# A change to a kernel

A Trainium2 kernel in raw Bass for eight cores. Each change is traced through the code before it is run; then its result is given, and at the end why.

## The inputs

From the reference program:

~~~python
kernel_name = 'mk_conv_seq_d4_conv_nchw16_3e5210'
~~~

The reference program's inputs, by name, type and shape, before any split over the cores:

~~~text
x: float32 [8, 16, 512, 512]
L0_conv_w1: float32 [16, 16, 3, 3]
L0_conv_b1: float32 [16]
L0_conv_w2: float32 [16, 16, 3, 3]
L0_conv_b2: float32 [16]
L1_conv_w1: float32 [16, 16, 3, 3]
L1_conv_b1: float32 [16]
L1_conv_w2: float32 [16, 16, 3, 3]
L1_conv_b2: float32 [16]
L2_conv_w1: float32 [16, 16, 3, 3]
L2_conv_b1: float32 [16]
L2_conv_w2: float32 [16, 16, 3, 3]
L2_conv_b2: float32 [16]
L3_conv_W1: float32 [1, 32]
L3_conv_b1: float32 [32]
L3_conv_W2: float32 [32, 16]
L3_conv_b2: float32 [16]
L3_conv_c: float32 []
L3_conv_L_multiplier: float32 []
L3_conv_init_L: float32 []
~~~

## The kernel

This version passes the check below.

~~~python
from contextlib import ExitStack
import numpy as np
import concourse.bass as bass
from concourse import mybir
ALU = mybir.AluOpType
ACT = mybir.ActivationFunctionType
F32 = mybir.dt.float32
CORES = 8
P = 128
IMAGES, CH, ROWS, COLS = 8, 16, 512, 512
Q = 32
HALF = 64
STEPS = 32
CONVS = 6
HIDDEN = 32
EPS = 1e-6
WIDTH = COLS + 2
PLANE = COLS // 2
TILES = 4
SHARED = (2, 4)
TURNED = (0, 0, 1, 1, 0, 0, 1)
NEAR = (3, 3, 3, 2, 3, 2)
FAR = (5, 3, 5, 2, 5, 2)
SUMS = 3
PAIR_SUMS = 2
NEAR_SUMS = {2: 2, 4: 2}
LATE = STEPS - 3
LAG = (2.5, 2.5, 2.5, 2.5, 2.5)
X_LAG = 1.3
def late(L, k):
    return L == 5 and k >= LATE
def order():
    done, ended, jobs, now = [0] * CONVS, {}, [], 0.0
    while len(jobs) < CONVS * STEPS:
        best = None
        for c in range(CONVS):
            k, L = done[c], c + 1
            if k == STEPS or (c and done[c - 1] <= min(k + 1, STEPS - 1)):
                continue
            if late(L, k):
                if done[1] < STEPS:
                    continue
            elif L < CONVS and (k >= done[L] + NEAR[L] or k >= done[L] + FAR[L]):
                continue
            if L < CONVS and L % 2 == 0 and k >= done[L + 1] + FAR[L]:
                continue
            if c == 0 and k >= done[1] + FAR[0]:
                continue
            ready = ended[c - 1, min(k + 1, STEPS - 1)] + LAG[c - 1] if c else X_LAG * k
            if best is None or (max(ready, now), -c) < best[:2]:
                best = (max(ready, now), -c, c, k)
        start, _, c, k = best
        now = start + (0.83 if c in SHARED else 1.0) + (0.33 if c == CONVS - 1 else 0.0)
        ended[c, k] = now
        done[c] += 1
        jobs.append((c, k))
    return jobs
JOBS = order()
TURN = {job: j for j, job in enumerate(JOBS)}
WHOLE = 25
def whole(L, k):
    return TURN[L - 1, k] < WHOLE
SHARED_TURNS = {job: n for n, job in enumerate(job for job in JOBS if job[0] in SHARED)}
WARMING = 4
REACH = 256 + 4 * (STEPS - 1) + 2
TABLE = REACH + COLS
SMALL = (("conv_bias", CONVS), ("w1", 1), ("b1", 1), ("out_bias", 1), ("scalars", 3))
LARGE = (("row_index", TILES * STEPS), ("w2", Q), ("distance", TABLE))
def parity(L, f):
    return (f + TURNED[L]) % 2
def seam(c, k, h, f):
    L, t = c + 1, parity(c + 1, f)
    if (h, f // 2) == (0, 0):
        first = 4 * k + 2 * t - 6 + L
        return first == -1 if L % 2 else first in (-2, 0)
    return L == CONVS and (h, f // 2, k, t) == (1, 1, STEPS - 1, 1)
def conv_kernel(nc, x, weights, small, large, out):
    with ExitStack() as ctx:
        def sb(name, shape, dt=F32):
            return ctx.enter_context(nc.sbuf_tensor(name, shape, dt))
        def sem(name):
            return ctx.enter_context(nc.semaphore(name))
        w_sb = [sb(f"w{c}", [P, 5 if c in SHARED else 3, 2, 2, Q]) for c in range(CONVS)]
        small_sb = sb("small_sb", [P, sum(n for _, n in SMALL)])
        large_sb = sb("large_sb", [P, sum(n for _, n in LARGE)])
        parts = {}
        for held, names in ((small_sb, SMALL), (large_sb, LARGE)):
            at = 0
            for name, n in names:
                parts[name] = held[:, at:at + n]
                at += n
        bias_sb, w1, b1, out_bias, scalars = (parts[n] for n, _ in SMALL)
        row_sb, w2, dist_sb = (parts[n] for n, _ in LARGE)
        nears = [sb(f"near{L}", [P, NEAR[L], 2, WIDTH]) for L in range(CONVS)]
        fars = [sb(f"far{L}", [P, FAR[L], 2, WIDTH]) for L in range(CONVS)]
        near_sums = {L: sb(f"near_sums{L}", [P, NEAR_SUMS[L], 2, PLANE]) for L in SHARED}
        far_sums = {L: sb(f"far_sums{L}", [P, PAIR_SUMS, 2, PLANE]) for L in SHARED}
        shared_sb = sb("shared_sb", [P, 2, 2, PLANE])
        hidden = sb("hidden", [P, 2, TILES, COLS])
        magnitude = sb("magnitude", [P, 4])
        final_bias = sb("final_bias", [P, 1])
        kept = [None] + [nc.dram_tensor(f"kept{L}", (2, Q, 2, WIDTH), F32, kind="Internal").ap() for L in range(1, CONVS)]
        ps = ctx.enter_context(nc.psum_tensor("ps", [P, 8, COLS], F32))
        small_in, large_in = sem("small_in"), sem("large_in")
        weights_in = [sem(f"weights_in{c}") for c in range(CONVS)]
        x_near_in = [sem(f"x_near_in{i}") for i in range(NEAR[0])]
        x_far_in = [sem(f"x_far_in{i}") for i in range(FAR[0])]
        zeros_made, padded = sem("zeros_made"), sem("padded")
        prep_v, prep_a = sem("prep_v"), sem("prep_a")
        final_bias_made = sem("final_bias_made")
        hidden_made, hidden_read = sem("hidden_made"), sem("hidden_read")
        conv_done = [sem(f"conv_done{c}") for c in range(CONVS)]
        near_made = [None] + [sem(f"near_made{L}") for L in range(1, CONVS + 1)]
        next_in = [None] + [[sem(f"next_in{L}_{i}") for i in range(FAR[L] + (3 if L == 5 else 0))] for L in range(1, CONVS)]
        weights_made = {c: sem(f"weights_made{c}") for c in SHARED}
        near_sums_made = {c: sem(f"near_sums_made{c}") for c in SHARED}
        far_sums_made = {c: sem(f"far_sums_made{c}") for c in SHARED}
        shared_done, shared_read = sem("shared_done"), sem("shared_read")
        added = {c: sem(f"added{c}") for c in SHARED}
        next_pool = [None] + [sem(f"next_pool{L}") for L in range(1, CONVS)]
        kept_in = [None] + [sem(f"kept_in{L}") for L in range(1, CONVS)]
        out_stored = [sem(f"out_stored{i}") for i in range(FAR[4])]
        block = ctx.enter_context(nc.Block())
        def half(h):
            return slice(HALF * h, HALF * (h + 1))
        def quad(q):
            return slice(Q * q, Q * (q + 1))
        def near(L, k):
            return nears[1][:, k - LATE, :, :] if late(L, k) else nears[L][:, k % NEAR[L], :, :]
        def far(L, k):
            return fars[1][:, k - LATE, :, :] if late(L, k) else fars[L][:, k % FAR[L], :, :]
        def sums(j):
            at = 2 * (j % SUMS)
            return ps[:, at:at + 2, :]
        def far_round(L, k):
            return (FAR[L] + k - LATE, 0) if late(L, k) else (k % FAR[L], k // FAR[L])
        def next_done(L, k):
            slot, round = far_round(L, k)
            return next_in[L][slot], 33 * round + 33
        def wait_slot(engine, L, k):
            if whole(L, k):
                slot, round = far_round(L, k)
                engine.wait_ge(next_in[L][slot], 33 * round + 32)
            else:
                wait_free(engine, L, k)
        def wait_near_free(engine, L, k):
            if late(L, k):
                engine.wait_ge(conv_done[1], STEPS)
            elif k >= NEAR[L]:
                engine.wait_ge(conv_done[L], k - NEAR[L] + 1)
        def wait_free(engine, L, k):
            if late(L, k):
                engine.wait_ge(conv_done[1], STEPS)
            elif k >= FAR[L]:
                engine.wait_ge(conv_done[L], k - FAR[L] + 1)
                if L % 2 == 0:
                    engine.wait_ge(near_made[L + 2], k - FAR[L] + 1)
                if L == 4:
                    engine.wait_ge(out_stored[k % FAR[4]], 16 * (k // FAR[4]))
        shared = ps[:, 2 * SUMS:2 * SUMS + 2, 0:PLANE]
        def by_parity(L, slot):
            if L in SHARED:
                return slot.rearrange("p s (o n) -> p s o n", o=2)[:, :, :, 0:PLANE]
            return slot[:, :, 1:COLS + 1].rearrange("p s (n o) -> p s o n", o=2)
        def sums_by_parity(j, c):
            if c in SHARED:
                return sums(j).rearrange("p s (o n) -> p s o n", o=2)
            return sums(j).rearrange("p s (n o) -> p s o n", o=2)
        @block.sync
        def _(sp):
            def load_near(k):
                sp.dma_start(near(0, k), x[k, 0]).then_inc(x_near_in[k % NEAR[0]], 16)
            def load_far(k):
                sp.dma_start(far(0, k), x[k, 1]).then_inc(x_far_in[k % FAR[0]], 16)
            def load_weights(c):
                sp.dma_start(w_sb[c][:, 0:3, :, :, :], weights[:, c]).then_inc(weights_in[c], 16)
            def complete_last(L):
                k = STEPS - 1
                wait_free(sp, L, k)
                sp.wait_ge(kept_in[L], 48 if L % 2 else 64)
                for i, q in enumerate((quad(TURNED[L]), quad(2 + TURNED[L]))):
                    sp.dma_start(far(L, k)[q, :, :], kept[L][i]).then_inc(next_in[L][far_round(L, k)[0]], 16)
            def hand_over(L, k):
                sp.wait_ge(near_made[L], k + 1)
                wait_free(sp, L, k)
                for q in (quad(1 - TURNED[L]), quad(3 - TURNED[L])):
                    sp.dma_start(far(L, k)[q, :, :], near(L, k)[q, :, :]).then_inc(next_in[L][far_round(L, k)[0]], 16)
            def keep(L):
                src, dst = near(L, 0), kept[L]
                low, high = quad(TURNED[L]), quad(2 + TURNED[L])
                sp.wait_ge(near_made[L], 1)
                if L % 2 == 0:
                    for i, (q, other) in enumerate(((low, high), (high, low))):
                        sp.dma_start(dst[i, :, 0, :], src[q, 1, :]).then_inc(kept_in[L], 16)
                        sp.dma_start(dst[i, :, 1, :], src[other, 0, :]).then_inc(kept_in[L], 16)
                else:
                    sp.dma_start(dst[0], src[high, :, :]).then_inc(kept_in[L], 16)
                    sp.dma_start(dst[1, :, 0, :], src[low, 1, :]).then_inc(kept_in[L], 16)
                    sp.dma_start(dst[1, :, 1, :], src[low, 0, :]).then_inc(kept_in[L], 16)
            for k in range(3):
                if k < NEAR[0]:
                    load_near(k)
                load_far(k)
            load_weights(1)
            load_far(3)
            sp.wait_ge(padded, 1)
            for c, k in JOBS:
                L = c + 1
                if c == 0 and k + NEAR[0] < STEPS:
                    sp.wait_ge(conv_done[0], k + 1)
                    if 0 in SHARED:
                        sp.wait_ge(near_sums_made[0], k + 1)
                    load_near(k + NEAR[0])
                if c == 0 and k == 0:
                    for slot in range(4, FAR[0]):
                        load_far(slot)
                elif c == 0 and k < 3:
                    load_weights(k + 1)
                elif c == 1 and k == 1:
                    sp.dma_start(large_sb[:, :], large).then_inc(large_in, 16)
                elif c == 1 and 2 <= k < 4:
                    load_weights(k + 2)
                if L < CONVS and k == 0:
                    keep(L)
                if c == 1 and k + FAR[0] < STEPS:
                    sp.wait_ge(conv_done[0], k + 1)
                    sp.wait_ge(near_made[2], k + 1)
                    if 0 in SHARED:
                        sp.wait_ge(far_sums_made[0], k + 1)
                    load_far(k + FAR[0])
                if L < CONVS and k == STEPS - 1:
                    complete_last(L)
                if L < CONVS and k < STEPS - 1 and not whole(L, k):
                    hand_over(L, k)
                if L == CONVS and k < STEPS - 1:
                    sp.wait_ge(near_made[L], k + 1)
                    sp.dma_start(out[k], far(4, k)).then_inc(out_stored[k % FAR[4]], 16)
                elif L == CONVS:
                    for strip in range(2):
                        sp.wait_ge(near_made[L], k + 1 + strip)
                        sp.dma_start(out[k, :, strip, :], far(4, k)[:, strip, :]).then_inc(out_stored[k % FAR[4]], 16)
            for i in range(FAR[4]):
                last = 16 if i == (STEPS - 1) % FAR[4] else 0
                sp.wait_ge(out_stored[i], 16 * ((STEPS - 1 - i) // FAR[4] + 1) + last)
        @block.tensor
        def _(pe):
            def position(k, to):
                pe.wait_ge(hidden_made, k + 1)
                for f in range(TILES):
                    for h in range(2):
                        mm = pe.matmul(to[quad(f), h, :], w2[half(h), :], hidden[half(h), k % 2, f, :],
                                       start=True, stop=False)
                mm.then_inc(hidden_read, 1)
            def wait_near(c, k):
                if c == 0:
                    pe.wait_ge(x_near_in[k % NEAR[0]], 16 * (k // NEAR[0] + 1))
                else:
                    pe.wait_ge(near_made[c], k + 1)
            def wait_far(c, k):
                if c == 0:
                    pe.wait_ge(x_far_in[k % FAR[0]], 16 * (k // FAR[0] + 1))
                else:
                    pe.wait_ge(*next_done(c, k))
                    if k < STEPS - 1:
                        pe.wait_ge(next_pool[c], k + 1)
            def wait_banks(j, c, k):
                if j >= SUMS:
                    before, at = JOBS[j - SUMS]
                    if before in SHARED:
                        pe.wait_ge(added[before], at + 1)
                    else:
                        pe.wait_ge(near_made[before + 1], at + 1)
                if c in SHARED and SHARED_TURNS[c, k] > 0:
                    pe.wait_ge(shared_read, SHARED_TURNS[c, k])
            def columns(c):
                if c not in SHARED:
                    return [(i, i, 0, COLS, i == 0, i == 2) for i in range(3)]
                return [(0, PLANE, 0, PLANE, True, False), (3, PLANE + 1, 0, PLANE, False, True), None,
                        (4, 0, PLANE, PLANE, True, False), (2, 1, PLANE, PLANE, False, True)]
            def conv(j, c, k):
                to, L = sums(j), c + 1
                if k == 0:
                    pe.wait_ge(weights_in[c], 16)
                    if c in SHARED:
                        pe.wait_ge(weights_made[c], 1)
                wait_banks(j, c, k)
                if L == CONVS:
                    position(k, to)
                for n, step in enumerate(columns(c)):
                    for t in range(2):
                        if n == 0:
                            (wait_far if t else wait_near)(c, k)
                        if step is None:
                            pe.wait_ge(far_sums_made[c] if t else near_sums_made[c], k + 1)
                            src = far_sums[c][:, k % PAIR_SUMS, :, :] if t else near_sums[c][:, k % NEAR_SUMS[c], :, :]
                            i, first, at, count, start, stop = 1, 0, 0, PLANE, True, True
                        else:
                            src = far(c, k) if t else near(c, k)
                            i, first, at, count, start, stop = step
                        for f in range(TILES):
                            if parity(L, f) != t:
                                continue
                            for h in range(2):
                                end = 1 if seam(c, k, h, f) else 0
                                tile = shared[quad(f), h, :] if step is None else to[quad(f), h, at:at + count]
                                mm = pe.matmul(tile, w_sb[c][half(h), i, t, end, :],
                                               src[half(h), f // 2, first:first + count],
                                               start=start and L < CONVS, stop=stop)
                    if step is None:
                        mm.then_inc(shared_done, 1)
                mm.then_inc(conv_done[c], 1)
            pe.wait_ge(zeros_made, 1)
            for _ in range(WARMING):
                for f in range(TILES):
                    for h in range(2):
                        pe.matmul(ps[quad(f), 6 + h, :], hidden[half(h), 0, 0, 0:Q], hidden[half(h), 0, 0, :], start=True, stop=True)
            pe.wait_ge(padded, 1)
            for j, (c, k) in enumerate(JOBS):
                conv(j, c, k)
        @block.gpsimd
        def _(pool):
            def pair_sums(L, src, to):
                both = by_parity(L, src)
                return nc.gpsimd.tensor_tensor(to, both[:, :, 0, :], both[:, :, 1, :], ALU.add)
            def input_sums(k):
                if k >= NEAR_SUMS[0]:
                    pool.wait_ge(conv_done[0], k - NEAR_SUMS[0] + 1)
                pool.wait_ge(x_near_in[k % NEAR[0]], 16 * (k // NEAR[0] + 1))
                pair_sums(0, near(0, k), near_sums[0][:, k % NEAR_SUMS[0], :, :]).then_inc(near_sums_made[0], 1)
                if k >= PAIR_SUMS:
                    pool.wait_ge(conv_done[0], k - PAIR_SUMS + 1)
                pool.wait_ge(x_far_in[k % FAR[0]], 16 * (k // FAR[0] + 1))
                pair_sums(0, far(0, k), far_sums[0][:, k % PAIR_SUMS, :, :]).then_inc(far_sums_made[0], 1)
            def hand_on(L, k):
                wait_slot(pool, L, k)
                pool.wait_ge(near_made[L], k + 2)
                q = quad(2 + TURNED[L])
                nc.gpsimd.tensor_copy(out=far(L, k)[q, :, :], in_=near(L, k + 1)[q, :, :]).then_inc(
                    next_pool[L], 1)
            def first_sums(L, k):
                pool.wait_ge(near_made[L], k + 1)
                if k >= NEAR_SUMS[L]:
                    pool.wait_ge(conv_done[L], k - NEAR_SUMS[L] + 1)
                pair_sums(L, near(L, k), near_sums[L][:, k % NEAR_SUMS[L], :, :]).then_inc(near_sums_made[L], 1)
            def second_sums(L, k):
                pool.wait_ge(*next_done(L, k))
                if k >= PAIR_SUMS:
                    pool.wait_ge(conv_done[L], k - PAIR_SUMS + 1)
                pair_sums(L, far(L, k), far_sums[L][:, k % PAIR_SUMS, :, :]).then_inc(far_sums_made[L], 1)
            for L in range(CONVS):
                at = slice(PLANE, WIDTH, PLANE + 1) if L in SHARED else slice(0, WIDTH, WIDTH - 1)
                if L > 0:
                    nc.gpsimd.memset(nears[L][:, :, :, at], 0.0)
                    last = nc.gpsimd.memset(fars[L][:, :, :, at], 0.0)
            last.then_inc(padded, 1)
            pool.wait_ge(padded, 1)
            before = padded, 1
            if 0 in SHARED:
                input_sums(0)
                before = far_sums_made[0], 1
            for c, k in JOBS:
                L = c + 1
                if c == 0 and 0 in SHARED and k + 1 < STEPS:
                    pool.wait_ge(*before)
                    input_sums(k + 1)
                    before = far_sums_made[0], k + 2
                if L in SHARED and k > 0:
                    pool.wait_ge(*before)
                    first_sums(L, k - 1)
                    before = near_sums_made[L], k
                if L < CONVS and k > 0:
                    pool.wait_ge(*before)
                    hand_on(L, k - 1)
                    before = next_pool[L], k
                if L in SHARED and k > 0:
                    pool.wait_ge(*before)
                    second_sums(L, k - 1)
                    before = far_sums_made[L], k
                if L in SHARED and k == STEPS - 1:
                    first_sums(L, k)
                    second_sums(L, k)
                    before = far_sums_made[L], k + 1
        @block.scalar
        def _(act):
            def prepare():
                act.wait_ge(prep_v, 5)
                nc.scalar.activation(dist_sb, dist_sb, ACT.Ln, bias=1.0).then_inc(prep_a, 1)
                nc.scalar.activation(row_sb, row_sb, ACT.Ln, bias=1.0).then_inc(prep_a, 1)
            def hidden_rows(k):
                if k < 2:
                    act.wait_ge(prep_v, 8)
                    act.wait_ge(prep_a, 2)
                else:
                    act.wait_ge(hidden_read, k - 1)
                for f in range(TILES):
                    row = 256 * (f // 2) + 4 * k + 2 * parity(CONVS, f)
                    width = COLS if k < 2 else min(COLS, row + P + 2)
                    at, which = REACH - row, f * STEPS + k
                    made = nc.scalar.activation(hidden[:, k % 2, f, 0:width], dist_sb[:, at:at + width], ACT.Relu,
                                                bias=b1, scale=row_sb[:, which:which + 1])
                made.then_inc(hidden_made, 1)
            def read_shared(c, k):
                n = SHARED_TURNS[c, k]
                act.wait_ge(shared_done, n + 1)
                if n >= 2:
                    before, at = list(SHARED_TURNS)[n - 2]
                    act.wait_ge(added[before], at + 1)
                nc.scalar.activation(shared_sb[:, n % 2, :, :], shared, ACT.Identity,
                                     bias=bias_sb[:, c:c + 1]).then_inc(shared_read, 1)
            def relu_level(j, c, k):
                L = c + 1
                to = near(L, k)[:, :, 1:COLS + 1]
                if c in SHARED:
                    read_shared(c, k)
                    act.wait_ge(added[c], k + 1)
                    nc.scalar.activation(to, to, ACT.Relu).then_inc(near_made[L], 1)
                else:
                    act.wait_ge(conv_done[c], k + 1)
                    wait_near_free(act, L, k)
                    if k == NEAR[L]:
                        act.wait_ge(kept_in[L], 48)
                    nc.scalar.activation(to, sums(j), ACT.Relu, bias=bias_sb[:, c:c + 1]).then_inc(near_made[L], 1)
                if k > 0:
                    hand_on(L, k - 1)
                if k == STEPS - 1:
                    wait_free(act, L, k)
                    act.wait_ge(near_made[L], k + 1)
                    for q in (quad(1 - TURNED[L]), quad(3 - TURNED[L])):
                        made = nc.scalar.activation(far(L, k)[q, :, :], near(L, k)[q, :, :], ACT.Copy)
                    made.then_inc(next_in[L][far_round(L, k)[0]], 1)
                elif whole(L, k):
                    wait_free(act, L, k)
                    act.wait_ge(near_made[L], k + 1)
                    nc.scalar.activation(far(L, k), near(L, k), ACT.Copy).then_inc(next_in[L][far_round(L, k)[0]], 32)
            def hand_on(L, k):
                wait_slot(act, L, k)
                act.wait_ge(near_made[L], k + 2)
                q = quad(TURNED[L])
                nc.scalar.activation(far(L, k)[q, :, :], near(L, k + 1)[q, :, :], ACT.Copy).then_inc(
                    next_in[L][far_round(L, k)[0]], 1)
            act.dma_start(w_sb[0][:, 0:3, :, :, :], weights[:, 0]).then_inc(weights_in[0], 16)
            act.dma_start(small_sb[:, :], small).then_inc(small_in, 16)
            act.wait_ge(zeros_made, 1)
            nc.scalar.activation(magnitude[:, 3:4], hidden[:, 0, 0, 0:1], ACT.Ln, bias=1.0)
            act.wait_ge(small_in, 16)
            act.wait_ge(padded, 1)
            for j, (c, k) in enumerate(JOBS):
                if c % 2 == 0:
                    relu_level(j, c, k)
                if (c, k) == (3, 1):
                    prepare()
                if (c, k) == (4, 1):
                    hidden_rows(0)
                    hidden_rows(1)
                if c == 5 and k + 2 < STEPS:
                    hidden_rows(k + 2)
        @block.vector
        def _(dve):
            def prepare():
                dve.wait_ge(large_in, 16)
                product, abs_c, threshold = magnitude[:, 0:1], magnitude[:, 1:2], magnitude[:, 2:3]
                nc.vector.tensor_tensor(product, scalars[:, 1:2], scalars[:, 2:3], ALU.mult).then_inc(prep_v, 1)
                nc.vector.scalar_tensor_tensor(out=abs_c, in0=scalars[:, 0:1], scalar=-1.0, in1=scalars[:, 0:1],
                                               op0=ALU.mult, op1=ALU.max).then_inc(prep_v, 1)
                dve.wait_ge(prep_v, 2)
                nc.vector.scalar_tensor_tensor(out=threshold, in0=product, scalar=-1.0, in1=product,
                                               op0=ALU.mult, op1=ALU.max).then_inc(prep_v, 1)
                nc.vector.tensor_scalar(dist_sb, dist_sb, abs_c, None, ALU.mult).then_inc(prep_v, 1)
                dve.wait_ge(prep_v, 3)
                nc.vector.tensor_scalar(row_sb, row_sb, threshold, abs_c, ALU.max, ALU.mult).then_inc(prep_v, 1)
            def prepare_rows():
                dve.wait_ge(prep_a, 2)
                nc.vector.tensor_scalar(row_sb, row_sb, EPS, None, ALU.add).then_inc(prep_v, 1)
                dve.wait_ge(prep_v, 6)
                nc.vector.reciprocal(row_sb, row_sb).then_inc(prep_v, 1)
                dve.wait_ge(prep_v, 7)
                nc.vector.tensor_scalar(row_sb, row_sb, w1, None, ALU.mult).then_inc(prep_v, 1)
            def weight_sums(c):
                dve.wait_ge(weights_in[c], 16)
                a_b_c = w_sb[c].rearrange("p i t e n -> p i (t e n)")
                nc.vector.tensor_tensor(a_b_c[:, 3, :], a_b_c[:, 2, :], a_b_c[:, 1, :], ALU.subtract)
                nc.vector.tensor_tensor(a_b_c[:, 4, :], a_b_c[:, 0, :], a_b_c[:, 1, :],
                                        ALU.subtract).then_inc(weights_made[c], 1)
            def add_shared(j, c, k):
                L = c + 1
                dve.wait_ge(conv_done[c], k + 1)
                wait_near_free(dve, L, k)
                if k == NEAR[L]:
                    dve.wait_ge(kept_in[L], 48)
                dve.wait_ge(shared_read, SHARED_TURNS[c, k] + 1)
                both = shared_sb[:, SHARED_TURNS[c, k] % 2, :, :].unsqueeze(2).broadcast_to((P, 2, 2, PLANE))
                nc.vector.tensor_tensor(by_parity(L, near(L, k)), sums_by_parity(j, c), both,
                                        ALU.add).then_inc(added[c], 1)
            def residual_level(j, c, k):
                L = c + 1
                dve.wait_ge(conv_done[c], k + 1)
                if L == 2:
                    dve.wait_ge(x_far_in[k % FAR[0]], 16 * (k // FAR[0] + 1))
                else:
                    dve.wait_ge(*next_done(L - 2, k))
                    if k < STEPS - 1:
                        dve.wait_ge(next_pool[L - 2], k + 1)
                if L < CONVS:
                    wait_near_free(dve, L, k)
                    if k == NEAR[L]:
                        dve.wait_ge(kept_in[L], 64)
                else:
                    dve.wait_ge(conv_done[4], k + 1)
                old = by_parity(L - 2, far(L - 2, k))
                to = old if L == CONVS else by_parity(L, near(L, k))
                bias = final_bias[:, 0:1] if L == CONVS else bias_sb[:, c:c + 1]
                for strip in range(2):
                    part = nc.vector.scalar_tensor_tensor(
                        out=to[:, strip, :, :], in0=sums_by_parity(j, c)[:, strip, :, :], scalar=bias,
                        in1=old[:, strip, :, :], op0=ALU.add, op1=ALU.add)
                    if strip or (L == CONVS and k == STEPS - 1):
                        part.then_inc(near_made[L], 1)
                if L == CONVS:
                    return
                if k > 0:
                    hand_on(L, k - 1)
                if k == STEPS - 1:
                    wait_free(dve, L, k)
                    dve.wait_ge(near_made[L], k + 1)
                    for q in (quad(1 - TURNED[L]), quad(3 - TURNED[L])):
                        made = nc.vector.tensor_copy(out=far(L, k)[q, :, :], in_=near(L, k)[q, :, :])
                    made.then_inc(next_in[L][far_round(L, k)[0]], 1)
                elif whole(L, k):
                    wait_free(dve, L, k)
                    dve.wait_ge(near_made[L], k + 1)
                    nc.vector.tensor_copy(out=far(L, k), in_=near(L, k)).then_inc(next_in[L][far_round(L, k)[0]], 32)
            def hand_on(L, k):
                wait_slot(dve, L, k)
                dve.wait_ge(near_made[L], k + 2)
                q = quad(TURNED[L])
                nc.vector.tensor_copy(out=far(L, k)[q, :, :], in_=near(L, k + 1)[q, :, :]).then_inc(
                    next_in[L][far_round(L, k)[0]], 1)
            nc.vector.memset(hidden[:, 0, 0, :], 0.0).then_inc(zeros_made, 1)
            if 0 in SHARED:
                weight_sums(0)
            dve.wait_ge(small_in, 16)
            nc.vector.tensor_tensor(final_bias[:, :], bias_sb[:, 5:6], out_bias, ALU.add).then_inc(final_bias_made, 1)
            dve.wait_ge(padded, 1)
            dve.wait_ge(final_bias_made, 1)
            for j, (c, k) in enumerate(JOBS):
                if c % 2:
                    residual_level(j, c, k)
                elif c in SHARED:
                    add_shared(j, c, k)
                if (c, k) == (2, 2):
                    prepare()
                if (c, k) == (4, 0):
                    prepare_rows()
                if k == 0 and c + 1 in SHARED:
                    weight_sums(c + 1)
def tiles_of(w, c):
    w = np.transpose(w, (2, 3, 1, 0))
    L = c + 1
    pairs = np.zeros((2, 2, CH, 2, 2, 3, 2, CH), w.dtype)
    for shift in range(3):
        for pair, row_in, row_out, dy in ((0, 0, 0, 0), (0, 1, 0, 1), (0, 1, 1, 0),
                                          (1, 0, 0, 2), (1, 0, 1, 1), (1, 1, 1, 2)):
            pairs[pair, row_in, :, :, :, shift, row_out, :] = w[dy, shift][:, None, None, :]
    if L % 2:
        pairs[0, 1, :, :, 1, :, 1, :] = 0
        pairs[1, 0, :, :, 1, :, 0, :] = 0
    else:
        begins = (3 - L // 2) % 2
        pairs[0, 0, :, begins, 1, :, 0, :] = 0
        pairs[1, 1, :, 1 - begins, 1, :, 1, :] = 0
    quads = np.empty_like(pairs)
    for t in range(2):
        for pair in range(2):
            quads[(t + pair + TURNED[c]) % 2, :, :, t] = pairs[pair, :, :, t]
    return np.tile(quads.reshape(HALF, 2, 2, 3, Q).transpose(0, 3, 1, 2, 4), (2, 1, 1, 1, 1))
def kernel(**inputs):
    import concourse.bacc as bacc
    from concourse.bass_utils import run_bass_kernel_spmd
    a = {k: np.asarray(v) for k, v in inputs.items()}
    f32 = np.float32
    def placed(L):
        return np.arange(COLS) % 2 * (PLANE + 1) + np.arange(COLS) // 2 if L in SHARED else np.arange(COLS) + 1
    def tiled(v):
        def pairs(first):
            return np.roll(v, -first, 1).reshape(CH, 2, 2, STEPS, 2, 2, COLS).transpose(3, 1, 4, 5, 0, 2, 6)
        near = pairs(-6)
        far = np.array(near)
        far[:, :, 0] = pairs(-2)[:, :, 0]
        tiles = np.zeros((STEPS, 2, P, 2, WIDTH), v.dtype)
        for i, level in enumerate((near, far)):
            tiles[:, i, :, :, placed(0)] = level.reshape(STEPS, P, 2, COLS).transpose(3, 0, 1, 2)
        return tiles
    convs = [(a[f"L{n}_conv_w{i}"], a[f"L{n}_conv_b{i}"]) for n in range(3) for i in (1, 2)]
    w2 = np.zeros((2, 2, HIDDEN, 2, CH), f32)
    for e in range(2):
        w2[:, e, :, e, :] = a["L3_conv_W2"]
    group = P * np.arange(2)[:, None] + np.arange(2)
    distance = np.maximum(REACH + group.reshape(4, 1) - np.arange(TABLE), 0)
    f, k = np.arange(TILES)[:, None], np.arange(STEPS)
    rows = (256 * (f // 2) + 4 * k + 2 * parity(CONVS, f)).reshape(1, -1) + group.reshape(4, 1)
    constants = {
        "conv_bias": np.stack([np.tile(b, 8) for _, b in convs], 1),
        "w1": np.tile(a["L3_conv_W1"].reshape(HIDDEN), 4),
        "b1": np.tile(a["L3_conv_b1"], 4),
        "out_bias": np.tile(a["L3_conv_b2"], 8),
        "scalars": np.tile(np.stack([a["L3_conv_c"], a["L3_conv_L_multiplier"], a["L3_conv_init_L"]]), P),
        "row_index": np.repeat(rows.astype(f32), Q, 0),
        "w2": w2,
        "distance": np.repeat(distance.astype(f32), Q, 0),
    }
    shared = {
        "weights": np.stack([tiles_of(w, c) for c, (w, _) in enumerate(convs)], 1),
        "small": np.concatenate([constants[n].reshape(P, -1) for n, _ in SMALL], 1),
        "large": np.concatenate([constants[n].reshape(P, -1) for n, _ in LARGE], 1),
    }
    shared = {name: np.ascontiguousarray(v) for name, v in shared.items()}
    in_maps = [{"x": tiled(a["x"][n]), **shared} for n in range(CORES)]
    nc = bacc.Bacc("TRN2", target_bir_lowering=False, num_devices=1)
    aps = {name: nc.dram_tensor(name, v.shape, mybir.dt.from_np(v.dtype), kind="ExternalInput").ap()
           for name, v in in_maps[0].items()}
    out = nc.dram_tensor("out", (STEPS, P, 2, WIDTH), F32, kind="ExternalOutput").ap()
    conv_kernel(nc, out=out, **aps)
    results = run_bass_kernel_spmd(nc, in_maps, core_ids=list(range(CORES))).results
    images = [np.asarray(r["out"])[:, :, :, placed(4)].reshape(STEPS, 2, 2, 2, CH, 2, COLS)[:, :, ::-1 if TURNED[CONVS] else 1]
              .transpose(4, 1, 5, 0, 2, 3, 6).reshape(CH, ROWS, COLS) for r in results]
    return np.stack(images)
~~~

## The check

Each version is built for the chip and then run in the instruction-level simulator with its race detector on. The run must end, and the outputs must be finite and agree with the reference within bounds. A version can fail by a data race, a semaphore race, a deadlock, NaN or inf, wrong values, a read of memory that it has not written, or a refusal by the build. The simulator fills memory that was never written with NaN and refuses most reads of bytes that still belong to an earlier tile. The race detector takes semaphore waits and drains, with what follows from them, as order. Queue order serves between TensorE's matmuls and transposes, except in the row-tile case below; on another engine it does not order a compute instruction's write after an earlier compute instruction's read, whatever the distance. It also counts as data races, when nothing orders them, two engines on one PSUM bank and 32-partition quadrant, reads included; two matmuls from different row tiles of one tiling mode into one bank and quadrant; and two Pool instructions in which different Q7 cores both read or both write the same 16 partitions, the cores being counted from each operand's start partition. A wait on an engine's compute instruction covers its earlier compute instructions. Most reads of SBUF or PSUM bytes last written under another tensor's name are refused, padding included.

## Change 1, to the kernel above

~~~diff
--- before.py
+++ after.py
@@ -156,7 +156,7 @@
                 if L % 2 == 0:
                     engine.wait_ge(near_made[L + 2], k - FAR[L] + 1)
                 if L == 4:
-                    engine.wait_ge(out_stored[k % FAR[4]], 16 * (k // FAR[4]))
+                    engine.wait_ge(out_stored[k % FAR[4]], 32 * (k // FAR[4]))
         shared = ps[:, 2 * SUMS:2 * SUMS + 2, 0:PLANE]
         def by_parity(L, slot):
             if L in SHARED:
@@ -232,16 +232,12 @@
                     complete_last(L)
                 if L < CONVS and k < STEPS - 1 and not whole(L, k):
                     hand_over(L, k)
-                if L == CONVS and k < STEPS - 1:
-                    sp.wait_ge(near_made[L], k + 1)
-                    sp.dma_start(out[k], far(4, k)).then_inc(out_stored[k % FAR[4]], 16)
-                elif L == CONVS:
+                if L == CONVS:
                     for strip in range(2):
-                        sp.wait_ge(near_made[L], k + 1 + strip)
+                        sp.wait_ge(near_made[L], 2 * k + 1 + strip)
                         sp.dma_start(out[k, :, strip, :], far(4, k)[:, strip, :]).then_inc(out_stored[k % FAR[4]], 16)
             for i in range(FAR[4]):
-                last = 16 if i == (STEPS - 1) % FAR[4] else 0
-                sp.wait_ge(out_stored[i], 16 * ((STEPS - 1 - i) // FAR[4] + 1) + last)
+                sp.wait_ge(out_stored[i], 32 * ((STEPS - 1 - i) // FAR[4] + 1))
         @block.tensor
         def _(pe):
             def position(k, to):
@@ -513,7 +509,7 @@
                     part = nc.vector.scalar_tensor_tensor(
                         out=to[:, strip, :, :], in0=sums_by_parity(j, c)[:, strip, :, :], scalar=bias,
                         in1=old[:, strip, :, :], op0=ALU.add, op1=ALU.add)
-                    if strip or (L == CONVS and k == STEPS - 1):
+                    if strip or L == CONVS:
                         part.then_inc(near_made[L], 1)
                 if L == CONVS:
                     return
~~~

### Trace

1. The diff, hunk by hunk.
 - `wait_free`, `L == 4`: the threshold on `out_stored[k % FAR[4]]` goes from 16 to 32 per round. It touches the five slots of `fars[4]`.
 - sync queue, `L == CONVS`: every k now stores two strips, waiting for `near_made[6]` at `2 * k + 1 + strip`. The tail wait becomes 32 per use of a slot. It touches `out`, `far(4, k)` and `out_stored`.
 - vector queue, `residual_level`: for L = 6 both strips of every k increment `near_made[6]`. Before, only strip 1 did, plus strip 0 at k = 31. The instructions read PSUM banks 2*(j%3) and 2*(j%3)+1.

2. `near_made[6]` by hand. Strip 0 of k = 0 brings it to 1 and strip 1 to 2. For k = 15 the values are 31 and 32, and for k = 31 they are 63 and 64. The stores wait for 1 and 2, 31 and 32, 63 and 64, so each store follows its own strip. Strip 0's store reads `[:, 0, :]` while the vector queue may be writing strip 1, which is a disjoint range. The increments come from one engine in a strict FIFO. The store waits agree with the new counts.

3. `out_stored` by hand, with FAR[4] = 5. Slot 0 holds k = 0, 5, ..., 30, seven uses, and the tail wait is 32*(31//5+1) = 224. Slot 1 holds k = 1, ..., 31, also seven, giving 224. Slot 2 holds six, and 32*(29//5+1) = 192. In flight together are two DMAs of 16 on one semaphore. The Trainium skill page on DMA warns that intermediate values do not tell which DMA landed. Does any wait use 16 modulo 32? All are multiples of 32, so both strips must have landed. The next round cannot add early either, since its stores need data written after the slot was freed. The semaphore holds.

4. Operands of the new stores: `out[k, :, strip, :]` is [128, 514] and `far(4, k)[:, strip, :]` is [128, 514], both F32. The passing code already uses this form at k = 31. The borders of the fars were zeroed by Pool before `padded`, and the level copies also carry them. Nothing is unwritten.

5. Next, every other wait on `near_made[6]`. Because its unit changed from one to two per step, each needs a look. The first is in `wait_free`: `engine.wait_ge(near_made[L + 2], k - FAR[L] + 1)` with L = 4. For k = 5 the threshold is 1, now reached after strip 0 of step 0 alone. Can a slot be overwritten while strip 1 still works on it? The next line waits for `out_stored[0] >= 32`, and strip 1's store was issued only after `near_made[6] >= 2`. For k = 20 it waits for 128, four uses of slot 0, the last being k = 15, whose second store followed value 32. For k = 30 it waits for 192, six uses, the last k = 25. This weakened wait is closed by the output semaphore.

6. The second reader is in the tensor queue, `wait_banks`:
 `before, at = JOBS[j - SUMS]` and, as 5 is not in SHARED, `pe.wait_ge(near_made[before + 1], at + 1)`.
 The diff does not touch it. For at = 0 it waits for 1, which is now strip 0 of step 0. That instruction reads bank 2*(j%3) only, as `sums_by_parity(j, c)[:, strip, :, :]` selects one bank. Strip 1 reads the second bank and is not covered. For at = 1 the threshold is 2, which step 0 alone satisfies. For at = 15 it is 16, reached after step 7. For at = 27 it is 28, reached after step 13. From at = 1 on, the wait says nothing about step `at` itself.

7. What does the tensor queue then write? `to = sums(j)`, the same pair of banks as job j-3, over all four quads and both h. Its first matmuls write `to[quad(f), h, ...]` with `start=True`, or `position` does so for c = 5. The vector queue's read for job j-3, (5, at), is in the same banks and all four quadrants.

8. Could another wait of job j order it behind the vector queue's work on job j-3? A wait on a vector result of job j-2 or j-1 would do so, as would one reached through them. Input waits are `near_made[c] >= k+1`, `next_done` and `next_pool`, the latest of which come from job (c-1, k+1), or (c-1, 31) at the end. `order()` starts a job no earlier than `ended + 2.5` of that producer. With one job of at most 1.33 between, a producer at j-2 would need an idle gap, and in the full middle, with six convolutions interleaved, such gaps are not what the schedule makes. Conv 0 waits for x loads, freed by `conv_done[0]` and an older `near_made[2]`. `conv_done` waits are not on vector results.

9. Another chain is `shared_read`. A shared job j waits for the ACT read of the previous shared turn. ACT may have passed `act.wait_ge(added[c], k + 1)` for a shared job at j-2 before reading at j-1. That would cover strip 1, but it needs j-2, j-1 and j all shared, or another special adjacency, after a conv 5 job. There are 29 or so conv 5 jobs with a successor three places on, and non-shared successors have no such wait. Pool's sums follow the producer of step 8, and its slot waits lead, among others, to output stores five steps old. Nothing covers all of them.

10. The `hidden_made` wait in `position` depends on ACT and `hidden_read`, neither of which waits for the vector result of (5, at). When the tensor queue is fast, its matmul reaches the banks unordered with the `scalar_tensor_tensor` read. The Trainium skill's PSUM page states that a TensorE write and a VectorE read on one bank and quadrant at once are a collision, and between two engines the check takes only waits and drains, with what follows from them, as order.

11. Weighing. The stores, the 32-unit counts and the slot reuse hold. The bank-reuse wait is left in the old unit and becomes nearly empty, so matmuls of job j are unordered with reads of job j-3's sums. Wrong sums could follow, but the detector should report the missing order first. No wait asks for more than is produced, so no hang is expected. The forecast is a data race on the PSUM banks of a conv 5 job.

Verdict before the run: it fails with a data race (chance of passing: 4 in 100).

### Result

The version failed with a data race.

~~~text
PsumBankConflict: PSUM bank conflict (core 0): PE WRITE(ps) and the earlier DVE READ(ps) both use PSUM bank 5, partitions 32-63, and nothing orders them: the earlier instruction is DVE instruction #71 and engine PE is only synchronized with DVE instructions through #70.
Prior Instruction I-10164 : DVE TensorScalarPtr out=[dt.float32@far4_set+514:[[5140, 128], [257, 2], [1, 256]]] in=[dt.float32@ps_set+2560:[[4096, 128], [1, 2], [2, 256]], dt.float32@final_bias_set:[[1, 128], [1, 1]], dt.float32@far4_set+514:[[5140, 128], [257, 2], [1, 256]]] op0=AluOpType.add reverse0=False op1=AluOpType.add reverse1=False apply_transpose=False is_tensor_scalar_addr=False is_scalar_tensor_tensor=True is_tensor_tensor_scan=False negate_second_output=False  update:S[near_made6]++1
Current Instruction I-2170 :  PE Matmult out=[dt.float32@ps_set+133632:[[4096, 32], [1, 256]]] in=[dt.float32@near2_set+197632:[[3084, 64], [1, 256]], dt.float32@w2_set+40960:[[640, 64], [1, 32]]] start_tensor_calc=True stop_tensor_calc=False tile_size=(64, 32) tile_position=(64, 32) 
~~~

## Trying a fix

Step 6 found this fault: `wait_banks` counts one increment per step. The message's PE write to bank 5, `ps_set+133632`, covers DVE only through #70; #71 is the strip 1 read at `ps_set+2560`. Both stale waits, including step 5's in `wait_free`, must count two increments per step.

~~~diff
--- before.py
+++ after.py
@@ -155,5 +155,5 @@
                 engine.wait_ge(conv_done[L], k - FAR[L] + 1)
                 if L % 2 == 0:
-                    engine.wait_ge(near_made[L + 2], k - FAR[L] + 1)
+                    engine.wait_ge(near_made[L + 2], (2 if L + 2 == CONVS else 1) * (k - FAR[L] + 1))
                 if L == 4:
                     engine.wait_ge(out_stored[k % FAR[4]], 32 * (k // FAR[4]))
@@ -266,5 +266,5 @@
                         pe.wait_ge(added[before], at + 1)
                     else:
-                        pe.wait_ge(near_made[before + 1], at + 1)
+                        pe.wait_ge(near_made[before + 1], (2 if before + 1 == CONVS else 1) * (at + 1))
                 if c in SHARED and SHARED_TURNS[c, k] > 0:
                     pe.wait_ge(shared_read, SHARED_TURNS[c, k])
~~~

Step `at` ends with `near_made[6]` at 2 * (at + 1), so both waits again cover both strips, as before the change. No threshold exceeds the 64 produced, and the work waited for is the same, so no new deadlock arises. The remaining risk is a semaphore race on `out_stored`, with two stores in flight per slot; its waits use only multiples of 32, and the old last step already ran in this form. Chance of passing: 94 in 100.

The patched version passed the check.

The run confirms that the missing PSUM order is gone and that the store counts pass with it; the patched version was not run on a chip. The patch cures the fault and keeps the strip stores. The cause's "must count two increments per step" is false for `wait_free`: by step 5 the `out_stored` wait already covers strip 1 there. That hunk aligns the count, and no run tested it alone.

## Why change 1 failed

The rule comes from the code and the message: where no other wait orders the reads of a pair of banks before the next write, the wait that frees the pair must reach the increment of the last read of both. Before the change, strip 1 gave the only increment of each step up to k = 30, so `at + 1` covered both strips.

A chip would be exposed too. The PSUM page says that a TensorE write and a VectorE read on one bank and quadrant at the same time raise an error, and that the colliding read mostly returns wrong data. Overwritten sums are also possible.

The trace in hindsight. Step 6 decided it, and the message confirms that no order sought in steps 8 to 10 covered the reported pair. Step 8 rests on a guess: the planned times 2.5 and 1.33 in `order()` fix the job list, but that the list has no idle gap letting a producer stand at j-2 was assumed, and the list was not run by hand. Step 9's three-job adjacency was likewise not looked up. The result settles one pair, not every successor. Step 5's closing of the weakened `wait_free` line by `out_stored` agrees with the code, but no run isolates it, since the patched version scales that line as well.

To carry over. When a semaphore's increments per step change, list every wait on it, including those that reach it through an index such as `near_made[before + 1]`, and recompute what each threshold now covers.
